# A change to a kernel

A Trainium2 kernel in Tile for eight cores. Each change is traced through the code before it is run; then its result is given, and at the end why.

## The inputs

From the reference program:

~~~python
kernel_name = 'mk_adaln_d1_jaxref_r8_7c9596'
~~~

The reference program's inputs, by name, type and shape, before any split over the cores:

~~~text
L0_attn_x: bfloat16 [4, 1024, 128]
L0_attn_W_q: bfloat16 [128, 128]
L0_attn_W_k: bfloat16 [128, 128]
L0_attn_W_v: bfloat16 [128, 128]
L0_attn_W_o: bfloat16 [128, 128]
L0_attn_gn_weight: bfloat16 [128]
L0_attn_gn_bias: bfloat16 [128]
L0_ffn_router_w: bfloat16 [8, 128]
L0_ffn_router_b: bfloat16 [8]
L0_ffn_w1: bfloat16 [8, 512, 128]
L0_ffn_b1: bfloat16 [8, 512]
L0_ffn_w2: bfloat16 [8, 128, 512]
L0_ffn_b2: bfloat16 [8, 128]
L0_ffn_ln_w: bfloat16 [128]
L0_ffn_ln_b: bfloat16 [128]
L0_c: bfloat16 [4, 128]
L0_wmod: bfloat16 [128, 768]
~~~

## The kernel

This version passes the check below. Lines that stand in the diff are not repeated here, as marked.

~~~python
import numpy as np
import ml_dtypes
import concourse.bass as bass
import concourse.tile as tile
from concourse import mybir
BF = mybir.dt.bfloat16
F32 = mybir.dt.float32
U32 = mybir.dt.uint32
ALU = mybir.AluOpType
ACT = mybir.ActivationFunctionType
ENG = mybir.EngineType
RG = [list(range(8))]
AX = ("core_a", "core_b", "hbm")
NH, DH, T = 16, 8, 512
def input_shard_spec():
    return {
        "L0_attn_x": (("core_a", "core_b"), "hbm", None),
        "L0_c": (("core_a", "core_b"), None),
        "L0_ffn_w1": (AX, None, None),
        "L0_ffn_w2": (AX, None, None),
    }
def _consts():
    gam = 1.0 - 2.0 ** (-5.0 - np.arange(NH, dtype=np.float64))
    gch = np.repeat(gam, DH)
    p = np.arange(128)
    i = np.arange(T)
    ident = np.eye(128)
    qtab = gch[:, None] ** i[None, :] / np.sqrt(DH)
    tok = (np.arange(4) * 128)[None, :, None] + p[:, None, None]
    vtab = gch[None, None, :] ** (-tok)
    mask = ((p % 64)[:, None] <= np.arange(64)[None, :]).astype(float)
    bd = (p[:, None] // 8 == p[None, :] // 8).astype(float)
    hm = ((p // 8) % 4)[:, None] == np.arange(4)[None, :]
    iota8 = np.broadcast_to(np.arange(8.0), (128, 8))
    zf = np.eye(128)
    zf[0, :] = -1.0
    zf[:, 0] = 0.0
    sel = np.zeros((128, 8, 128))
    sel[np.arange(8), np.arange(8), 0] = 1.0
    ca = np.concatenate([ident, mask, bd, iota8], 1).astype(ml_dtypes.bfloat16)
    cb = np.concatenate([qtab, vtab.reshape(128, 512)], 1).astype(ml_dtypes.bfloat16)
    bdg = bd * (gch**T)[:, None]
    cf = np.concatenate([bd / 16.0, bdg, hm.astype(float)], 1).astype(np.float32)
    cc = np.concatenate([zf, sel.reshape(128, 1024)], 1).astype(ml_dtypes.bfloat16)
    return ca, cb, cf, cc
def kernel(tc: tile.TileContext, ins: dict, outs: list) -> None:
    with tc.manual_schedule(
        engines={ENG.PE, ENG.DVE, ENG.Activation, ENG.Pool, ENG.SP}
    ):
        _body(tc, ins, outs)
def _body(tc, ins, outs):
    from contextlib import ExitStack
    nc = tc.nc
    x = ins["L0_attn_x"]
    out = outs[0]
    tabs = _consts()
    ca_d, cb_d, cf_d, cz_d = (
        nc.inline_tensor(t, name=f"tabs_{i}") for i, t in enumerate(tabs)
    )
    V, S_, PE, G = nc.vector, nc.scalar, nc.tensor, nc.gpsimd
    XAX = mybir.AxisListType.X
    with ExitStack() as es:
        pool = es.enter_context(tc.sbuf_pool(name="sb", bufs=1))
        work = es.enter_context(tc.sbuf_pool(name="wk", bufs=4))
        ps = es.enter_context(tc.psum_pool(name="ps", bufs=1))
        def sb(shape, dt, name):
            return pool.tile(shape, dt, name=name)
        def bank(b, shape, dt, name):
            return ps.tile(shape, dt, name=name, tag=f"bank{b}", bufs=1)
        w_mine = sb([128, 2, 512], BF, "w_mine")
        w1_all = sb([128, 8, 512], BF, "w1_all")
        w2_all = sb([128, 8, 512], BF, "w2_all")
        sx_mine = sb([128, 8], F32, "sx_mine")
        sx_all = sb([128, 18, 8], F32, "sx_all")
# ... lines 75 to 81 stand in the diff
        wn = sb([128, 4, 128], BF, "wn")
        cat = sb([128, 328], BF, "cat")
        cbt = sb([128, 1024], BF, "cbt")
        czt = sb([128, 1152], BF, "czt")
        cft = sb([128, 260], F32, "cft")
        rwn = sb([8, 128], BF, "rwn")
        c_col = sb([128, 1], BF, "c_col")
# ... lines 89 to 95 stand in the diff
        lnb = sb([128, 128], BF, "lnb")
        vz = sb([128, 4, 4, 128], BF, "vz")
        eps5 = sb([128, 1], F32, "eps5")
        eps12 = sb([128, 1], F32, "eps12")
        mhalf = sb([128, 2], F32, "mhalf")
        xn2 = sb([128, 4, 128], BF, "xn2")
        sink = sb([128, 1], F32, "sink")
        def col(ap):
            return ap.rearrange("o c -> c o")
        vpid = V.partition_id()
        pslot = V.snap((vpid & 6) + 9 - (vpid & 1) * 9)
        cc = es.enter_context(
            tc.collective(
# ... lines 109 to 117 stand in the diff
        sync = nc.sync
        sync.dma_start(out=x_own[:], in_=x[0].rearrange("(p n) c -> p n c", n=4))
        nc.scalar.dma_start(out=c_col[:], in_=col(ins["L0_c"][:, :]))
        sync.dma_start(out=cat[:], in_=ca_d[:, :])
        sync.dma_start(out=wmod[:], in_=ins["L0_wmod"][:, :])
        sync.dma_start(out=wn[:, 2, :], in_=ins["L0_attn_W_v"][:, :])
        sync.dma_start(out=wn[:, 1, :], in_=ins["L0_attn_W_k"][:, :])
        sync.dma_start(out=wn[:, 0, :], in_=ins["L0_attn_W_q"][:, :])
        sync.dma_start(
            out=w1n[:], in_=ins["L0_ffn_w1"][0].rearrange("(p f) h -> p f h", f=4)
        )
        G.dma_start(out=w2n[:], in_=ins["L0_ffn_w2"][0])
        G.dma_start(out=wn[:, 3, :], in_=ins["L0_attn_W_o"][:, :])
        G.dma_start(out=rwn[:], in_=ins["L0_ffn_router_w"][:, :])
        G.dma_start(out=gn_col[:, 0:1], in_=col(ins["L0_attn_gn_weight"][None, :]))
        G.dma_start(out=gn_col[:, 1:2], in_=col(ins["L0_attn_gn_bias"][None, :]))
        sync.dma_start(out=cbt[:], in_=cb_d[:, :])
        sync.dma_start(out=cft[:], in_=cf_d[:, :])
        sync.dma_start(out=czt[:], in_=cz_d[:, :])
        sync.dma_start(out=b1n[:], in_=ins["L0_ffn_b1"][:, :])
        sync.dma_start(
            out=lnw[:], in_=ins["L0_ffn_ln_w"][None, :].broadcast_to([128, 128])
        )
        sync.dma_start(
            out=lnb[:], in_=ins["L0_ffn_ln_b"][None, :].broadcast_to([128, 128])
# ... lines 143 to 152 stand in the diff
        gavg, bdg, hm = cft[:, 0:128], cft[:, 128:256], cft[:, 256:260]
        zf = czt[:, 0:128]
        def sel(e, k=8):
            return czt[0:k, 128 + 128 * e : 256 + 128 * e]
        wz = sb([128, 512], BF, "wz")
# ... lines 158 to 168 stand in the diff
        th = sb([128, 1], F32, "th")
        scf = sb([128, 1], F32, "scf")
        sc = sb([128, 2], BF, "sc")
        sc_rep = sb([128, 2, 128], BF, "sc_rep")
        st1 = sb([128, 4, 6], F32, "st1")
        mv1 = sb([128, 4, 2], F32, "mv1")
        rs1 = sb([128, 4], F32, "rs1")
        S_.activation(th[:], c_col[:], ACT.Tanh, scale=0.5)
        S_.activation(sink[:], sink[:], ACT.Sqrt)
        for n in range(3):
            V.bn_stats(st1[:, n, :], x_own[:, n, :])
        V.tensor_scalar(th[:], th[:], 0.5, 0.5, ALU.mult, ALU.add)
        V.bn_stats(st1[:, 3, :], x_own[:, 3, :])
        V.tensor_tensor(scf[:], th[:], c_col[:], ALU.mult)
        for n in range(2):
            V.bn_aggr(mv1[:, n, :], st1[:, n, :])
        V.tensor_copy(sc[:, 0:1], scf[:])
        for n in range(2, 4):
# ... lines 187 to 193 stand in the diff
        wt_ps = bank(0, [128, 384], BF, "wt_ps")
        w1_ps = bank(2, [128, 512], BF, "w1_ps")
        wT = sb([128, 384], BF, "wT")
        def mod_col(n, k):
            for j in range(2):
                PE.matmul(
                    mod_ps[:, n : n + 1], lhsT=wmod[:, k * 128 : (k + 1) * 128],
                    rhs=sc[:, j : j + 1], start=(j == 0), stop=(j == 1),
# ... lines 202 to 207 stand in the diff
        hT = sb([128, 512], BF, "hT")
        hTv = hT[:].rearrange("c (p n) -> c n p", n=4)
        V.reciprocal(rs1[:], rs1[:])
        xt = [bank(4 + h, [128, 2, 128], BF, f"xt{h}") for h in range(2)]
        for n in range(4):
            V.tensor_scalar(
                xn[:, n, :], x_own[:, n, :], mv1[:, n, 0:1], rs1[:, n : n + 1],
                ALU.subtract, ALU.mult,
            )
            PE.transpose(xt[n // 2][:, n % 2, :], xn[:, n, :], ident)
            if n == 0:
                V.tensor_copy(modc[:], mod_ps[:])
            if n == 1:
                V.tensor_scalar(modc[:, 1:4:2], modc[:, 1:4:2], 1.0, None, ALU.add)
        S_.copy(wT[:], wt_ps[:])
        S_.activation(hTv[:, 0:2, :], xt[0][:], ACT.Identity, bias=sa, scale=ca1)
# ... lines 224 to 233 stand in the diff
        k_ps = bank(7, [128, 4, 128], F32, "k_ps")
        for dst, o in ((v_ps, 256), (k_ps, 128)):
            for t in range(4):
                PE.matmul(
                    dst[:, t, :], lhsT=hT[:, t * 128 : (t + 1) * 128],
                    rhs=wT[:, o : o + 128], start=True, stop=True,
# ... lines 240 to 270 stand in the diff
            return bass.AP(
                tensor=zv.tensor, offset=zv.offset, ap=[list(zv.ap[0])] + mr + [[1, 8]]
            )
        for t in range(4):
            V.tensor_tensor(
                vz_view(t, 0, 128, "mr"),
                v_ps[:, t, :].rearrange("p (r m e) -> p m r e", r=4, m=4),
                vtab[:, t * 128 : (t + 1) * 128].rearrange(
                    "p (r m e) -> p m r e", r=4, m=4
                ),
                ALU.mult,
# ... lines 282 to 301 stand in the diff
        def scores(tp, r, b):
            sp = bank(b, [128, 512], F32, f"sc{tp}{r}")
            sc_ps[tp, r] = sp
            return sp
        def score_mm(tp, rs):
            for w in range(2):
                for r in rs:
                    for s in range(2):
                        c = 4 * tp + 2 * w + s
                        PE.matmul(
                            sc_ps[tp, r][64 * s : 64 * s + 64, w * 256 : w * 256 + 256],
                            lhsT=kT[32 * r : 32 * r + 32, c * 64 : c * 64 + 64],
                            rhs=qm[32 * r : 32 * r + 32, c, :, :],
                            start=True, stop=True,
                        )
        def score_copy(tp, r):
            S_.copy(Ar[:, 4 * tp + r, :], sc_ps[tp, r][:])
        def score_mask(tp, r, direct=False):
            src = sc_ps[tp, r][:] if direct else Ar[:, 4 * tp + r, :]
            V.tensor_tensor(
                A[r][:, 2 * tp : 2 * tp + 2].rearrange("p w m i -> p (w m) i"),
                src.rearrange("p (w i) -> p w i", i=64),
                mask[:, None, :].to_broadcast([128, 8, 64]),
# ... lines 325 to 331 stand in the diff
            PE.matmul(
                sts[c // 4][:, c % 4, :], lhsT=ktok[0:p1, t, :],
                rhs=vz_view(t, 0, p1, "rm"), start=start, stop=True,
                skip_group_check=True,
            )
        def states(c):
            for t in range(c // 2):
                st_mm(c, t, 128, c == 4 and t == 0)
            if c % 2:
                st_mm(c, c // 2, 64, False)
        for t in range(4):
            st_mm(0, t, 128, t == 0)
        for c in range(1, 4):
            states(c)
        V.tensor_tensor(stm[:], sts[0][:, 0, :], bdg, ALU.mult)
        V.tensor_reduce(
            sx_mine[:], stm[:].rearrange("p (h e) -> p e h", e=8), XAX, ALU.add
        )
        inc_x = cc.remote_dma_broadcast_einops(
            sx_all[:, 0:8, :], sx_mine[:], remote_sem=cc.sems[1],
# ... lines 352 to 392 stand in the diff
            bd.rearrange("p (h e) -> p h e", e=8),
# ... lines 394 to 404 stand in the diff
        wf = sb([128, 8, 512], BF, "wf")
        fb = {}
# ... lines 407 to 447 stand in the diff
        yT = sb([128, 512], BF, "yT")
        yTv = yT[:].rearrange("p (a t s i) -> p a s t i", a=2, s=2, i=64)
        for a, bs in enumerate(((5, 3), (6, 7))):
            for s in range(2):
                y[a, s] = bank(bs[s], [128, 2, 64], F32, f"y{a}{s}")
            values(2 * a)
            values(2 * a + 1)
            for s in range(2):
                PE.matmul(
                    y[a, s][:], lhsT=Sp[:], rhs=qv[:, a, s], start=False, stop=True,
                    skip_group_check=True,
                )
            for s in range(2):
                V.bn_stats(st2[:, 2 * a + s, :], y[a, s][:].rearrange("p t i -> p (t i)"))
                S_.copy(yTv[:, a, s], y[a, s][:])
# ... lines 463 to 471 stand in the diff
            ALU.mult, ALU.add,
        )
# ... lines 474 to 487 stand in the diff
            PE.matmul(
                gs[:], lhsT=gavg,
                rhs=st_all[:, bass.ds(pbase + k, 1), :].rearrange("p o f -> p (o f)"),
                start=(k == 0), stop=(k == 1),
            )
        gm = sb([128, 1], F32, "gm")
        nv = sb([128, 1], F32, "nv")
        rsg = sb([128, 1], F32, "rsg")
        V.tensor_copy(gm[:], gs[:, 0:1])
        V.scalar_tensor_tensor(nv[:], gm[:], gm[:], gs[:, 1:2], ALU.mult, ALU.subtract)
        S_.activation(rsg[:], nv[:], ACT.Sqrt, bias=eps5[:], scale=-1.0)
        V.reciprocal(rsg[:], rsg[:])
        ynT = sb([128, 512], BF, "ynT")
        V.tensor_scalar(ynT[:], yT[:], gm[:], rsg[:], ALU.subtract, ALU.mult)
        x2 = [bank(6 + h, [128, 2, 128], F32, f"x2_{h}") for h in range(2)]
        for h in range(2):
            PE.matmul(
                x2[h][:], lhsT=ident, rhs=x_own[:, 2 * h : 2 * h + 2, :],
                start=True, stop=False, skip_group_check=True,
            )
            PE.matmul(
# ... lines 509 to 514 stand in the diff
        PE.matmul(rr_ps[:, 128:136], lhsT=sel(0, 1), rhs=rb[:], start=False, stop=True)
        for n in range(4):
            PE.matmul(
                x2[n // 2][:, n % 2, :], lhsT=ynT[:, n::4], rhs=wog[:],
                start=False, stop=True, skip_group_check=True,
# ... lines 520 to 535 stand in the diff
        def ln2_apply(h):
            hs = slice(2 * h, 2 * h + 2)
            V.reciprocal(rs3[:, hs], rs3[:, hs])
            x2t = bank((5, 3)[h], [128, 2, 128], BF, f"x2t{h}")
            for n in (2 * h, 2 * h + 1):
                V.tensor_scalar(
                    xn2[:, n, 1:128], x2[h][:, n % 2, 1:128], mv3[:, n, 0:1],
# ... lines 543 to 579 stand in the diff
                        v[:], lhsT=g[:, f, w * 128 : (w + 1) * 128],
                        rhs=w2_all[:, e, f * 128 : (f + 1) * 128],
# ... lines 582 to 590 stand in the diff
                    )
                else:
                    V.scalar_tensor_tensor(
                        acc[:, n, :], vb[i, w][:], cw[:, n, e : e + 1], acc[:, n, :],
# ... lines 595 to 601 stand in the diff
        lg = bank(MISC, [128, 4, 8], F32, "lg")
        for n in range(4):
            PE.matmul(
                lg[:, n, :], lhsT=h2T[:, n, :], rhs=rrf[:, 128:136], start=True, stop=True
            )
        gs_.append(layer1(1))
        top = sb([128, 4, 8], F32, "top")
        tix = sb([128, 4, 8], U32, "tix")
        tif = sb([128, 4, 2], F32, "tif")
        dl = sb([128, 4, 1], F32, "dl")
        eq = sb([128, 2, 4, 8], F32, "eq")
        em = sb([128, 4, 8], F32, "em")
        ed = sb([128, 4, 8], F32, "ed")
        cwb = sb([128, 4, 8], BF, "cwb")
        for n in range(4):
            V.max(top[:, n, :], lg[:, n, :])
        V.tensor_tensor(dl[:], top[:, :, 0:1], top[:, :, 1:2], ALU.subtract)
        S_.activation(dl[:], dl[:], ACT.Tanh, scale=0.5)
        for n in range(4):
            V.max_index(tix[:, n, :], top[:, n, :], lg[:, n, :])
        V.tensor_copy(tif[:], tix[:, :, 0:2])
        for k in range(2):
            V.tensor_tensor(
                eq[:, k, :, :], iota8[:, None, :].to_broadcast([128, 4, 8]),
                tif[:, :, k : k + 1].to_broadcast([128, 4, 8]), ALU.is_equal,
            )
        V.tensor_tensor(ed[:], eq[:, 0], eq[:, 1], ALU.subtract)
        V.tensor_tensor(em[:], eq[:, 0], eq[:, 1], ALU.add)
        V.tensor_scalar(em[:], em[:], 0.5, None, ALU.mult)
        V.tensor_tensor(ed[:], ed[:], dl[:].to_broadcast([128, 4, 8]), ALU.mult)
        V.scalar_tensor_tensor(cw[:], ed[:], 0.5, em[:], ALU.mult, ALU.add)
        V.tensor_copy(cwb[:], cw[:])
        cc.wait_inc(cc.sems[2], inc_w2, acquire=[w2_all[:]])
        cwT = sb([8, 512], BF, "cwT")
        def cw_transpose():
            cwT_ps = bank(MISC, [8, 512], BF, "cwT_ps")
# ... lines 638 to 647 stand in the diff
                )
                PE.matmul(
                    i_ps[:, w, :], lhsT=cwT[:, n * 128 : (n + 1) * 128], rhs=b2n[:],
# ... lines 651 to 721 stand in the diff
~~~

## The check

Each version is built for the chip and then run in the instruction-level simulator with its race detector on. The run must end, and the outputs must be finite and agree with the reference within bounds. A version can fail by a data race, a semaphore race, a deadlock, NaN or inf, wrong values, a read of memory that it has not written, or a refusal by the build. The simulator fills memory that was never written with NaN and refuses most reads of bytes that still belong to an earlier tile. Tile gives a tile its slot at its first write; tiles of one tag take their slots in the order in which the code first writes them, while other ready work may be reordered; a deadlock over slots is found when the kernel is built.

## Change 1, to the kernel above

~~~diff
--- before.py
+++ after.py
@@ -75,7 +75,7 @@
         st_mine = sb([128, 2], F32, "st_mine")
         st_all = sb([128, 8, 2], F32, "st_all")
         o_mine = sb([128, 4, 128], BF, "o_mine")
-        o_all = [sb([128, 8, 256], BF, f"o_all{h}") for h in range(2)]
+        o_all = [sb([128, 8, k * 128], BF, f"o_all{k}{j}") for j, k in enumerate((2, 1, 1))]
         x_own = sb([128, 4, 128], BF, "x_own")
         w1n = sb([128, 4, 128], BF, "w1n")
         w2n = sb([128, 512], BF, "w2n")
@@ -89,7 +89,7 @@
         gn_col = sb([128, 2], BF, "gn_col")
         wmod = sb([128, 768], BF, "wmod")
         b1n = sb([8, 512], BF, "b1n")
-        b1p = sb([128, 4, 512], BF, "b1p")
+        b1p = sb([128, 3, 512], BF, "b1p")
         b2n = sb([8, 128], BF, "b2n")
         rb = sb([1, 8], BF, "rb")
         lnw = sb([128, 128], BF, "lnw")
@@ -109,9 +109,9 @@
                 replica_groups=RG,
                 shared_outs=[
                     w1_all[:], w2_all[:], sx_all[:, 0:8, :], st_all[:],
-                    o_all[0][:], o_all[1][:],
+                    o_all[0][:], o_all[1][:], o_all[2][:],
                 ],
-                sems=6,
+                sems=7,
             )
         )
         es.enter_context(nc.allow_non_contiguous_dma(reason="columns of 128"))
@@ -143,10 +143,6 @@
         )
         sync.dma_start(out=b2n[:], in_=ins["L0_ffn_b2"][:, :])
         sync.dma_start(out=rb[:], in_=ins["L0_ffn_router_b"][None, :])
-        G.memset(b1p[:], 0.0)
-        sync.dma_start(
-            out=b1p[0:1, :, :], in_=ins["L0_ffn_b1"][None, 4:8, :]
-        )
         ident, mask = cat[:, 0:128], cat[:, 128:192]
         bd, iota8 = cat[:, 192:320], cat[:, 320:328]
         qtab, vtab = cbt[:, 0:512], cbt[:, 512:1024]
@@ -158,11 +154,11 @@
         V.memset(wz[:], 0.0)
         V.memset(eps5[:], 1e-5)
         V.memset(sink[:], 0.0)
-        V.memset(vz[:], 0.0)
         V.memset(sx_all[:, 8:18, :], 0.0)
         V.memset(eps12[:], 1e-12)
         V.memset(mhalf[:], -0.5)
         V.memset(xn2[:, :, 0:1], 1.0)
+        G.memset(vz[:], 0.0)
         warm = bank(6, [128, 512], F32, "warm")
         for _ in range(6):
             PE.matmul(warm[:], lhsT=wz[:, 0:128], rhs=wz[:], start=True, stop=True)
@@ -187,7 +183,7 @@
             V.bn_aggr(mv1[:, n, :], st1[:, n, :])
         V.tensor_tensor(sc[:, 1:2], scf[:], sc[:, 0:1], ALU.subtract)
         S_.activation(rs1[:], mv1[:, :, 1], ACT.Sqrt, bias=eps5[:])
-        G.tensor_copy(sc_rep[:], sc[:, :, None].to_broadcast([128, 2, 128]))
+        V.tensor_copy(sc_rep[:], sc[:, :, None].to_broadcast([128, 2, 128]))
         mod_ps = bank(1, [128, 4], F32, "mod_ps")
         modc = sb([128, 4], F32, "modc")
         sa, ca1, sbm, cb1 = (modc[:, k : k + 1] for k in range(4))
@@ -202,6 +198,16 @@
                 )
         for n, k in enumerate((0, 1, 3, 4)):
             mod_col(n, k)
+        g_ps = bank(7, [128, 256], F32, "g_ps")
+        for n, k in enumerate((2, 5)):
+            for j in range(2):
+                PE.matmul(
+                    g_ps[:, n * 128 : (n + 1) * 128], lhsT=sc_rep[:, j, :],
+                    rhs=wmod[:, k * 128 : (k + 1) * 128], start=(j == 0), stop=(j == 1),
+                )
+        gsb = sb([128, 256], F32, "gsb")
+        owr = sb([128, 136], BF, "owr")
+        S_.copy(gsb[:], g_ps[:])
         for k in (2, 1, 0):
             PE.transpose(wt_ps[:, k * 128 : (k + 1) * 128], wn[:, k, :], ident)
         xn = sb([128, 4, 128], BF, "xn")
@@ -224,10 +230,26 @@
         V.tensor_scalar(hTv[:, 2:4, :], xt[1][:], ca1, sa, ALU.mult, ALU.add)
         for f in range(4):
             PE.transpose(w1_ps[:, f * 128 : (f + 1) * 128], w1n[:, f, :], ident)
+        o_ps = bank(3, [128, 136], BF, "o_ps")
+        PE.transpose(o_ps[:, 0:128], wn[:, 3, :], ident)
+        PE.transpose(o_ps[:, 128:136], rwn[:], ident[0:8, 0:8])
         S_.copy(w_mine[:, 0, :], w1_ps[:])
+        S_.copy(owr[:], o_ps[:])
+        gab = sb([128, 256], F32, "gab")
+        gsg = sb([128, 256], F32, "gsg")
+        ga, gb = gab[:, 0:128], gab[:, 128:256]
+        wo = sb([128, 128], BF, "wo")
+        wog = sb([128, 128], BF, "wog")
+        gnf = sb([128, 2], F32, "gnf")
+        gnb_rep = sb([128, 128], BF, "gnb_rep")
+        G.tensor_scalar(gab[:], gsb[:], -0.25, None, ALU.min)
         inc_w1 = cc.remote_dma_broadcast_einops(
             w1_all[:], w_mine[:, 0, :], remote_sem=cc.sems[0], repeat="R p f -> S p R f"
         )
+        G.tensor_scalar(gsg[:], gsb[:], 0.25, -0.25, ALU.max, ALU.add)
+        G.tensor_tensor(gab[:], gab[:], gsg[:], ALU.add)
+        G.tensor_scalar(gsg[:], gsb[:], 0.0, 0.5, ALU.is_ge, ALU.mult)
+        G.tensor_copy(gnf[:], gn_col[:])
         q_ps = bank(0, [128, 512], F32, "q_ps")
         kT_ps = bank(4, [128, 512], F32, "kT_ps")
         v_ps = bank(6, [128, 4, 128], F32, "v_ps")
@@ -240,31 +262,14 @@
                 )
         PE.matmul(q_ps[:], lhsT=wT[:, 0:128], rhs=hT[:], start=True, stop=True)
         PE.matmul(kT_ps[:], lhsT=wT[:, 128:256], rhs=hT[:], start=True, stop=True)
-        g_ps = bank(1, [128, 256], F32, "g_ps")
-        for n, k in enumerate((2, 5)):
-            for j in range(2):
-                PE.matmul(
-                    g_ps[:, n * 128 : (n + 1) * 128], lhsT=sc_rep[:, j, :],
-                    rhs=wmod[:, k * 128 : (k + 1) * 128], start=(j == 0), stop=(j == 1),
-                )
-        o_ps = bank(5, [128, 136], BF, "o_ps")
-        PE.transpose(o_ps[:, 0:128], wn[:, 3, :], ident)
-        PE.transpose(o_ps[:, 128:136], rwn[:], ident[0:8, 0:8])
-        w2_ps = bank(3, [128, 512], BF, "w2_ps")
-        for f in range(4):
-            PE.transpose(w2_ps[:, f * 128 : (f + 1) * 128], w2n[:, f::4], ident)
         qT = sb([128, 512], BF, "qT")
         kT = sb([128, 512], BF, "kT")
         ktok = sb([128, 4, 128], BF, "ktok")
-        gsb = sb([128, 256], F32, "gsb")
-        owr = sb([128, 136], BF, "owr")
         M = sb([128, 128], BF, "M")
         qm = sb([128, 8, 4, 64], BF, "qm")
         qTv = qT[:].rearrange("p (c i) -> p c i", i=64)
         S_.copy(ktok[:], k_ps[:])
-        S_.copy(gsb[:], g_ps[:])
         S_.copy(kT[:], kT_ps[:])
-        S_.copy(owr[:], o_ps[:])
         def vz_view(t, p0, p1, order):
             zv = vz[p0:p1, t, :, :].rearrange("p m f -> p (m f)")
             mr = [[136, 4], [32, 4]] if order == "mr" else [[32, 4], [136, 4]]
@@ -282,20 +287,8 @@
             )
         V.tensor_tensor(qT[:], q_ps[:], qtab, ALU.mult)
         S_.mul(qm[:, :, 3, :], qTv, hm[:, 3:4])
-        S_.copy(w_mine[:, 1, :], w2_ps[:])
         for m in range(3):
             V.tensor_scalar(qm[:, :, m, :], qTv, hm[:, m : m + 1], None, ALU.mult)
-        gab = sb([128, 256], F32, "gab")
-        gsg = sb([128, 256], F32, "gsg")
-        ga, gb = gab[:, 0:128], gab[:, 128:256]
-        wo = sb([128, 128], BF, "wo")
-        wog = sb([128, 128], BF, "wog")
-        gnf = sb([128, 2], F32, "gnf")
-        gnb_rep = sb([128, 128], BF, "gnb_rep")
-        G.tensor_copy(gnf[:], gn_col[:])
-        G.tensor_copy(gnb_rep[:], gn_col[:, 1:2].to_broadcast([128, 128]))
-        G.tensor_scalar(gsg[:], gsb[:], 0.25, -0.25, ALU.max, ALU.add)
-        G.tensor_scalar(gab[:], gsb[:], -0.25, None, ALU.min)
         A = [sb([128, 4, 4, 64], BF, f"a{r}") for r in range(4)]
         Ar = sb([128, 8, 512], BF, "Ar")
         sc_ps = {}
@@ -325,7 +318,6 @@
                 ALU.mult,
             )
         S = sb([128, 8, 128], BF, "S")
-        Sr = sb([128, 8, 128], BF, "Sr")
         stm = sb([128, 128], F32, "stm")
         sts = [bank(6, [128, 4, 128], F32, "stA"), bank(7, [128, 4, 128], F32, "stB")]
         def st_mm(c, t, p1, start):
@@ -352,41 +344,35 @@
             repeat="R p f -> S p R f",
         )
         G.tensor_tensor(gab[:], gab[:], gsg[:], ALU.add)
-        G.tensor_scalar(gsg[:], gsb[:], 0.0, 0.5, ALU.is_ge, ALU.mult)
-        G.tensor_tensor(gab[:], gab[:], gsg[:], ALU.add)
         G.tensor_tensor(wo[:], owr[:, 0:128], ga, ALU.mult)
         G.tensor_scalar(wog[:], wo[:], gnf[:, 0:1], None, ALU.mult)
-        inc_w2 = cc.remote_dma_broadcast_einops(
-            w2_all[:], w_mine[:, 1, :], remote_sem=cc.sems[2], repeat="R p f -> S p R f"
+        G.tensor_copy(gnb_rep[:], gn_col[:, 1:2].to_broadcast([128, 128]))
+        bdc = bd[:, None, :]
+        V.tensor_tensor(
+            S[:, 1:4, :], sts[0][:, 1:4, :], bdc.to_broadcast([128, 3, 128]), ALU.mult
         )
         for r, b in zip(range(4), (2, 1, 5, 3)):
             scores(0, r, b)
         score_mm(0, (0, 1, 2, 3))
-        S_.copy(Sr[:, 1:4, :], sts[0][:, 1:4, :])
+        scores(1, 0, 0)
+        scores(1, 1, 4)
+        score_mm(1, (0, 1))
         score_mask(0, 0, direct=True)
         for r in range(1, 4):
             score_copy(0, r)
         for c in range(4, 8):
             states(c)
-        scores(1, 0, 0)
-        scores(1, 1, 4)
-        score_mm(1, (0, 1))
         scores(1, 2, 2)
         scores(1, 3, 1)
         score_mm(1, (2, 3))
-        score_copy(1, 0)
-        S_.copy(Sr[:, 4:8, :], sts[1][:])
+        for r in range(4):
+            score_copy(1, r)
         for r in range(1, 4):
-            score_copy(1, r)
-        score_mask(0, 1)
+            score_mask(0, r)
         V.tensor_tensor(
-            S[:, 1:4, :], Sr[:, 1:4, :], bd[:, None, :].to_broadcast([128, 3, 128]),
-            ALU.mult,
-        )
-        score_mask(0, 2)
-        score_mask(0, 3)
+            S[:, 4:8, :], sts[1][:], bdc.to_broadcast([128, 4, 128]), ALU.mult
+        )
         Sp = sb([128, 128], BF, "Sp")
-        score_mask(1, 0)
         cc.wait_inc(cc.sems[1], inc_x, acquire=[sx_all[:, 0:8, :]])
         V.tensor_tensor(
             Sp[:].rearrange("p (h e) -> p h e", e=8),
@@ -394,11 +380,7 @@
             sx_all[:, bass.ds(pslot, 1), :].to_broadcast([128, 16, 8]),
             ALU.mult,
         )
-        V.tensor_tensor(
-            S[:, 4:8, :], Sr[:, 4:8, :], bd[:, None, :].to_broadcast([128, 4, 128]),
-            ALU.mult,
-        )
-        for r in range(1, 4):
+        for r in range(4):
             score_mask(1, r)
         S_.mul(M[:], zf, cb1)
         S_.copy(M[:, 0:1], sbm)
@@ -407,41 +389,43 @@
         def fold_mm(e, b):
             u = bank(b, [128, 512], F32, f"fold{e}")
             fb[e] = u
-            PE.matmul(u[:], lhsT=M[:], rhs=w1_all[:, e, :], start=True, stop=e >= 4)
-            if e < 4:
+            PE.matmul(u[:], lhsT=M[:], rhs=w1_all[:, e, :], start=True, stop=e >= 5)
+            if e < 5:
                 PE.matmul(
                     u[:].rearrange("p (f q) -> p f q", f=4), lhsT=sel(e),
                     rhs=b1n[:].rearrange("e (q f) -> e f q", f=4),
                     start=False, stop=True,
                 )
         def fold_out(e):
-            if e < 4:
+            if e < 5:
                 S_.copy(wf[:, e, :], fb[e][:])
             else:
                 V.tensor_tensor(
                     wf[:, e, :].rearrange("p (f q) -> p f q", f=4),
                     fb[e][:].rearrange("p (f q) -> p f q", f=4),
-                    b1p[:, e - 4, :].rearrange("p (q f) -> p f q", f=4),
+                    b1p[:, e - 5, :].rearrange("p (q f) -> p f q", f=4),
                     ALU.add,
                 )
         y = {}
         def values(t):
+            u = t % 2
             for s in range(2):
-                yt, u = y[t // 2, s], t % 2
                 c = 2 * t + s
-                cs = slice(c * 64, c * 64 + 64)
                 if c > 0:
                     PE.matmul(
-                        yt[:, u, :], lhsT=S[:, c, :], rhs=qT[:, cs],
+                        y[t // 2, s][:, u, :], lhsT=S[:, c, :],
+                        rhs=qT[:, c * 64 : c * 64 + 64],
                         start=(u == 0), stop=False, skip_group_check=True,
                     )
-                for m in range(4):
+            for m in range(4):
+                for s in range(2):
                     for r in range(4):
                         PE.matmul(
-                            yt[32 * r : 32 * r + 32, u, :],
+                            y[t // 2, s][32 * r : 32 * r + 32, u, :],
                             lhsT=vz[64 * s : 64 * s + 64, t, m, 32 * r : 32 * r + 32],
                             rhs=A[r][64 * s : 64 * s + 64, t, m, :],
-                            start=(c == 0 and m == 0), stop=False, skip_group_check=True,
+                            start=(t == 0 and s == 0 and m == 0), stop=False,
+                            skip_group_check=True,
                         )
         qv = qT[:].rearrange("p (a t s i) -> p a s t i", a=2, s=2, i=64)
         st2 = sb([128, 4, 6], F32, "st2")
@@ -463,9 +447,7 @@
             if a == 0:
                 cc.wait_inc(cc.sems[0], inc_w1, acquire=[w1_all[:]])
                 fold_mm(0, 0)
-                fold_mm(1, 4)
-                tpid = PE.partition_id()
-                pbase = PE.snap(tpid & 6)
+                fold_out(0)
         V.bn_aggr(st_mine[:], st2[:].rearrange("p s f -> p (s f)"))
         V.scalar_tensor_tensor(
             st_mine[:, 1:2], st_mine[:, 0:1], st_mine[:, 0:1], st_mine[:, 1:2],
@@ -474,14 +456,23 @@
         inc_s = cc.remote_dma_broadcast_einops(
             st_all[:], st_mine[:], remote_sem=cc.sems[3], repeat="R p f -> S p R f"
         )
-        fold_out(0)
-        fold_out(1)
         lwg = sb([128, 128], F32, "lwg")
         lbg = sb([128, 128], F32, "lbg")
+        fold_mm(1, 4)
+        w2_ps = bank(1, [128, 512], BF, "w2_ps")
+        for f in range(4):
+            PE.transpose(w2_ps[:, f * 128 : (f + 1) * 128], w2n[:, f::4], ident)
+        tpid = PE.partition_id()
+        pbase = PE.snap(tpid & 6)
+        fold_out(1)
+        S_.copy(w_mine[:, 1, :], w2_ps[:])
+        inc_w2 = cc.remote_dma_broadcast_einops(
+            w2_all[:], w_mine[:, 1, :], remote_sem=cc.sems[2], repeat="R p f -> S p R f"
+        )
         G.tensor_tensor(lwg[:], lnw[:], gb, ALU.mult)
         G.tensor_tensor(lbg[:], lnb[:], gb, ALU.mult)
-        fold_mm(2, 2)
-        fold_out(2)
+        G.memset(b1p[:], 0.0)
+        sync.dma_start(out=b1p[0:1, :, :], in_=ins["L0_ffn_b1"][None, 5:8, :])
         cc.wait_inc(cc.sems[3], inc_s, acquire=[st_all[:]])
         gs = bank(5, [128, 2], F32, "gs")
         for k in range(2):
@@ -509,6 +500,7 @@
                 x2[h][:], lhsT=gnb_rep[:], rhs=wo[:, None, :].to_broadcast([128, 2, 128]),
                 start=False, stop=False, skip_group_check=True,
             )
+        fold_mm(2, 2)
         rr_ps = bank(3, [128, 136], F32, "rr_ps")
         PE.matmul(rr_ps[:, 0:128], lhsT=M[:], rhs=ident, start=True, stop=True)
         PE.matmul(rr_ps[:, 128:136], lhsT=M[:], rhs=owr[:, 128:136], start=True, stop=False)
@@ -520,16 +512,19 @@
             )
         rrf = sb([128, 136], BF, "rrf")
         S_.copy(rrf[:], rr_ps[:])
-        fold_mm(3, 1)
+        fold_out(2)
+        fold_mm(3, 0)
+        fold_mm(4, 4)
         st3 = sb([128, 4, 6], F32, "st3")
         mv3 = sb([128, 4, 2], F32, "mv3")
         rs3 = sb([128, 4], F32, "rs3")
         h2T = sb([128, 4, 128], BF, "h2T")
         x2b = sb([128, 4, 128], F32, "x2b")
         def ln2_stats(h):
-            hs = slice(2 * h, 2 * h + 2)
             for n in (2 * h, 2 * h + 1):
                 V.bn_stats(st3[:, n, :], x2[h][:, n % 2, :])
+        def ln2_aggr(h):
+            hs = slice(2 * h, 2 * h + 2)
             for n in (2 * h, 2 * h + 1):
                 V.bn_aggr(mv3[:, n, :], st3[:, n, :])
             S_.activation(rs3[:, hs], mv3[:, hs, 1], ACT.Sqrt, bias=eps5[:])
@@ -543,37 +538,53 @@
                     rs3[:, n : n + 1], ALU.subtract, ALU.mult,
                 )
                 PE.transpose(x2t[:, n % 2, :], xn2[:, n, :], ident)
-            S_.copy(x2b[:, hs, :], x2[h][:])
-            V.tensor_copy(h2T[:, hs, :], x2t[:])
+            return x2t
+        def ln2_out(h, x2t):
+            V.tensor_copy(h2T[:, 2 * h : 2 * h + 2, :], x2t[:])
+        def x2_out(h):
+            S_.copy(x2b[:, 2 * h : 2 * h + 2, :], x2[h][:])
         ln2_stats(0)
+        ln2_aggr(0)
         ln2_stats(1)
+        x2t0 = ln2_apply(0)
+        ln2_aggr(1)
+        ln2_out(0, x2t0)
+        fold_out(3)
         S_.activation(sink[:], sink[:], ACT.Gelu)
-        fold_out(3)
-        ln2_apply(0)
+        fold_out(4)
         acc = sb([128, 4, 128], F32, "acc")
         cw = sb([128, 4, 8], F32, "cw")
         ring = (0, 4, 2, 1, 6)
         vbank = (5, 7)
         MISC = 3
-        order = [(h, e) for h in range(2) for e in range(8)]
+        groups = ((0, 1), (2,), (3,))
+        order = [(q, e) for q in range(3) for e in range(8)]
+        NS = len(order)
+        ring = (1, 2, 0, 4, 6)
+        slot = [0]
+        vbank = (5, 7)
+        MISC = 3
         def layer1(i):
-            h, e = order[i]
-            g = work.tile([128, 4, 256], BF, name="g", tag="g")
-            for k in range(2):
-                u = bank(ring[(2 * i + k) % 5], [128, 2, 256], F32, f"u{h}_{e}_{k}")
-                for j in range(2):
-                    f = 2 * k + j
+            q, e = order[i]
+            ns = groups[q]
+            k = len(ns)
+            g = work.tile([128, 4, 128 * k], BF, name="g", tag=f"g{k}")
+            for j in range(k):
+                u = bank(ring[slot[0] % 5], [128, 4 // k, 128 * k], F32, f"u{q}_{e}_{j}")
+                slot[0] += 1
+                fs = range(4 // k * j, 4 // k * (j + 1))
+                for f in fs:
                     PE.matmul(
-                        u[:, j, :], lhsT=wf[:, e, f * 128 : (f + 1) * 128],
-                        rhs=h2T[:, 2 * h : 2 * h + 2, :], start=True, stop=True,
+                        u[:, f - fs[0], :], lhsT=wf[:, e, f * 128 : (f + 1) * 128],
+                        rhs=h2T[:, ns[0] : ns[-1] + 1, :], start=True, stop=True,
                     )
-                S_.activation(g[:, 2 * k : 2 * k + 2, :], u[:], ACT.Gelu)
+                S_.activation(g[:, fs[0] : fs[-1] + 1, :], u[:], ACT.Gelu)
             return g
         vb = {}
         def layer2(i, g):
-            h, e = order[i]
-            for w in range(2):
-                v = bank(vbank[w], [128, 128], F32, f"v{h}_{e}_{w}")
+            q, e = order[i]
+            for w, n in enumerate(groups[q]):
+                v = bank(vbank[(i if q else w) % 2], [128, 128], F32, f"v{q}_{e}_{w}")
                 vb[i, w] = v
                 for f in range(4):
                     PE.matmul(
@@ -582,9 +593,8 @@
                         start=(f == 0), stop=(f == 3),
                     )
         def combine(i):
-            h, e = order[i]
-            for w in range(2):
-                n = 2 * h + w
+            q, e = order[i]
+            for w, n in enumerate(groups[q]):
                 if e == 0:
                     V.tensor_scalar(
                         acc[:, n, :], vb[i, w][:], cw[:, n, 0:1], None, ALU.mult
@@ -595,7 +605,9 @@
                         ALU.mult, ALU.add,
                     )
         gs_ = [layer1(0)]
-        ln2_apply(1)
+        x2_out(0)
+        ln2_out(1, ln2_apply(1))
+        x2_out(1)
         G.tensor_tensor(
             x2b[:], x2b[:], lbg[:, None, :].to_broadcast([128, 4, 128]), ALU.add
         )
@@ -638,10 +650,10 @@
             for n in range(4):
                 PE.transpose(cwT_ps[:, n * 128 : (n + 1) * 128], cwb[:, n, :], ident)
             V.tensor_copy(cwT[:], cwT_ps[:])
-        def residual(h):
-            i_ps = bank(MISC, [128, 2, 128], F32, f"i_ps{h}")
-            for w in range(2):
-                n = 2 * h + w
+        def residual(q):
+            ns = groups[q]
+            i_ps = bank(MISC, [128, len(ns), 128], F32, f"i_ps{q}")
+            for w, n in enumerate(ns):
                 PE.matmul(
                     i_ps[:, w, :], lhsT=h2T[:, n, :], rhs=rrf[:, 0:128],
                     start=True, stop=False,
@@ -651,71 +663,73 @@
                     start=False, stop=True,
                 )
             return i_ps
-        def add_residual(h, i_ps):
-            V.tensor_tensor(
-                acc[:, 2 * h : 2 * h + 2, :], acc[:, 2 * h : 2 * h + 2, :], i_ps[:],
-                ALU.add,
-            )
+        def add_residual(q, i_ps):
+            a = acc[:, groups[q][0] : groups[q][-1] + 1, :]
+            V.tensor_tensor(a, a, i_ps[:], ALU.add)
         st4 = sb([128, 4, 6], F32, "st4")
         mv4 = sb([128, 4, 2], F32, "mv4")
         rs4 = sb([128, 4], F32, "rs4")
         z = sb([128, 4, 128], F32, "z")
-        def finish_half(h):
-            hs = slice(2 * h, 2 * h + 2)
-            for n in (2 * h, 2 * h + 1):
+        def finish(q):
+            ns = groups[q]
+            hs = slice(ns[0], ns[-1] + 1)
+            for n in ns:
                 V.bn_stats(st4[:, n, :], acc[:, n, :])
-            for n in (2 * h, 2 * h + 1):
+            for n in ns:
                 V.bn_aggr(mv4[:, n, :], st4[:, n, :])
-            if h == 0:
+            if q < 2:
                 G.tensor_scalar(rs4[:, hs], mv4[:, hs, 1], 1e-12, None, ALU.add)
-                G.tensor_tensor(rs4[:, hs], rs4[:, hs], mhalf[:], ALU.pow)
+                G.tensor_tensor(rs4[:, hs], rs4[:, hs], mhalf[:, 0 : len(ns)], ALU.pow)
             else:
                 S_.activation(rs4[:, hs], mv4[:, hs, 1], ACT.Sqrt, bias=eps12[:])
-            for n in (2 * h, 2 * h + 1):
+            for n in ns:
                 V.scalar_tensor_tensor(
                     z[:, n, :], acc[:, n, :], mv4[:, n, 0:1], lwg[:],
                     ALU.subtract, ALU.mult,
                 )
-            if h == 1:
+            if q == 2:
                 V.reciprocal(rs4[:, hs], rs4[:, hs])
-        def send_half(h):
-            hs = slice(2 * h, 2 * h + 2)
-            for n in (2 * h, 2 * h + 1):
+        def send(q):
+            ns = groups[q]
+            for n in ns:
                 V.scalar_tensor_tensor(
                     o_mine[:, n, :], z[:, n, :], rs4[:, n : n + 1], x2b[:, n, :],
                     ALU.mult, ALU.add,
                 )
             return cc.remote_dma_broadcast_einops(
-                o_all[h][:], o_mine[:, hs, :].rearrange("p n c -> p (n c)"),
-                remote_sem=cc.sems[4 + h], repeat="R p f -> S p R f",
-            )
-        def store_half(h, inc):
-            cc.wait_inc(cc.sems[4 + h], inc, acquire=[o_all[h][:]])
-            dst = out[:, :, :].flatten().rearrange(
-                "(r p h f) -> p r h f", r=8, p=128, h=2
-            )
-            sync.dma_start(out=dst[:, :, h, :], in_=o_all[h][:])
-        inc0 = None
-        for i in range(16):
-            h, e = order[i]
+                o_all[q][:], o_mine[:, ns[0] : ns[-1] + 1, :].rearrange("p n c -> p (n c)"),
+                remote_sem=cc.sems[4 + q], repeat="R p f -> S p R f",
+            )
+        def store(q, inc):
+            cc.wait_inc(cc.sems[4 + q], inc, acquire=[o_all[q][:]])
+            dst = out[:, :, :].flatten().rearrange("(r p n f) -> p r n f", r=8, p=128, n=4)
+            ns = groups[q]
+            sync.dma_start(
+                out=dst[:, :, ns[0] : ns[-1] + 1, :],
+                in_=o_all[q][:].rearrange("p r (n f) -> p r n f", f=128),
+            )
+        incs = {}
+        for i in range(NS):
+            q, e = order[i]
             layer2(i, gs_[i])
-            if i < 4:
-                fold_mm(4 + i, MISC)
-                fold_out(4 + i)
-            if i == 4:
+            if i < 3:
+                fold_mm(5 + i, MISC)
+            if i == 3:
                 cw_transpose()
-            if i in (6, 9):
-                i_ps = residual(h)
+            if (q, e) in ((0, 6), (1, 4), (2, 4)):
+                i_ps = residual(q)
             combine(i)
-            if i in (6, 9):
-                add_residual(h, i_ps)
-            if i == 7:
-                finish_half(0)
-            if i == 9:
-                inc0 = send_half(0)
-            if i + 2 < 16:
+            if i < 3:
+                fold_out(5 + i)
+            if (q, e) in ((0, 6), (1, 4), (2, 4)):
+                add_residual(q, i_ps)
+            if e == 7:
+                finish(q)
+            if e == 3 and q > 0:
+                incs[q - 1] = send(q - 1)
+            if i + 2 < NS:
                 gs_.append(layer1(i + 2))
-        finish_half(1)
-        inc1 = send_half(1)
-        store_half(0, inc0)
-        store_half(1, inc1)
+                gs_.append(layer1(i + 2))
+        incs[2] = send(2)
+        for q in range(3):
+            store(q, incs[q])
~~~

### Trace

1. Hunks in order.
- `o_all` becomes three tiles of 256, 128 and 128 columns. `b1p` shrinks to 3 rows. `shared_outs` gains one entry and `sems` becomes 7.
- The early `b1p` memset and DMA leave; the `vz` memset moves to `G`; `sc_rep` moves to `V`.
- `g_ps` moves to bank 7 and `o_ps` to bank 3, both earlier. The gate arithmetic on `G` is split around the w1 broadcast.
- `Sr` goes, and `S` is masked straight from `sts`. Score order changes.
- Folds 0..4 use `sel(e)`, and 5..7 use `b1p[:, e - 5]`. The `values` loops are swapped.
- `w2_ps` moves to bank 1, with the w2 broadcast later. `b1p` is filled after it.
- `fold_mm` 2, 3 and 4 go to banks 2, 0 and 4. LN2 is split into stats, aggr, apply and out.
- `groups = ((0, 1), (2,), (3,))` gives 24 items. Pool tags are `g2` and `g1` (bufs 4), with ring `(1, 2, 0, 4, 6)`.
- Residual, finish, send and store go by group. The main loop is rewritten and its tail changes.

2. Gate values: does the split keep the sum? `gab = min(gsb, -0.25)`, then `gsg = max(gsb, 0.25) - 0.25`, then `gab += gsg`, then `gsg = (gsb >= 0) * 0.5`. The kept later line `G.tensor_tensor(gab[:], gab[:], gsg[:], ALU.add)` adds the last term before `wo` reads `ga`. The same three terms are summed. `gsb` is an SBUF copy made by `S_.copy(gsb[:], g_ps[:])`, so Pool touches no PSUM.

3. Early PSUM. `g_ps` in bank 7 is read by `S_.copy(gsb...)` before `k_ps` is first written there. `o_ps` in bank 3 is read by `S_.copy(owr...)` before the bank-3 scores. `w2_ps` in bank 1 follows score (1,3), which `score_copy(1, r)` has emptied. `S` reads one PSUM input (`sts`) and one SBUF input (`bdc`), which respects the Trainium skill's PSUM page: a VectorE instruction may take at most one tensor input from PSUM.

4. `b1p`: rows 0..2 hold experts 5, 6 and 7 through `ins["L0_ffn_b1"][None, 5:8, :]`, shape [1,3,512] against `b1p[0:1, :, :]`. The memset precedes the DMA, and `fold_out(5)` comes later. Index `e - 5` runs 0..2. Folds 0..4 take the bias through `sel(e)`, whose table has 8 entries. This agrees.

5. `values`: the start flag is set for t=0, s=0, m=0 on each of four quadrants. For s=1 at t=0 the first matmul is the c=1 state term with `start=(u == 0)`, true, covering all partitions of `y[0,1]`. For t=2, c=4 and c=5 start in the same way. For t=1, u=1 and nothing restarts. The state term still precedes the m loop, so no partial sum is cleared.

6. Banks before the loop: `fold_mm(3, 0)` and `fold_mm(4, 4)` are emptied by `fold_out(3)` and `fold_out(4)`. `layer1(0)` takes banks 1 and 2, and `layer1(1)` takes 0 and 4. Bank 6 (`x2_0`) is emptied by `x2_out(0)`. This closes.

7. Loop tail. The hunk leaves the context line `gs_.append(layer1(i + 2))` and adds the same line again. Is the header consistent with both standing there? The replaced groups net to +2 lines, which is 71 to 73, so both calls are in the new text. Both are inside `if i + 2 < NS:`.

8. Contents of `gs_`: entries 0 and 1 are items 0 and 1. Trip i=0 adds item 2 twice (entries 2, 3), i=1 adds item 3 twice (4, 5), i=2 item 4 twice (6, 7), i=3 item 5 twice (8, 9), and i=4 item 6 twice (10, 11). `layer2(i, gs_[i])` therefore pairs entry 3 (hidden state of expert 2) with `w2_all` of expert 3, and entry 4 (item 3) with expert 4. Middle trip i=8 (q=1) reads entry 8, item 5 of group 0, and its columns 0:128 fit the 256-wide tile, so no shape error stops it. Last trip i=23 reads entry 23, which is item 12. Run to the end, this gives wrong values.

9. Can it run to the end? Tag `g2` has 4 slots. Entry j reuses the slot of entry j-4, which is read by `layer2(j-4)` in trip j-4. Entry j is written in trip (j-2)//2.
- j=6: trip 2, needs layer2(2) of the same trip, issued earlier. Fine.
- j=7: trip 2, needs layer2(3). ACT waits at the Gelu, while PE may still finish entry 7's matmuls and enter trip 3. Released.
- j=8: trip 3, needs layer2(4). PE fills u banks for 8.0, 8.1, 9.0 and 9.1, four of the five ring banks, and reaches layer2(4). Released.

10. j=9: ACT waits at the first Gelu into entry 9 for entry 5's slot, freed after `layer2(5, gs_[5])` in trip 5. PE, after layer2(4), still has entries 10 and 11 of trip 4 to issue. From 9.0 the ring gives 9.0, 9.1, 10.0, 10.1 and 11.0 five distinct banks. Matmul group 11.1 needs the bank of 9.0, whose only reader is the blocked Gelu. `layer2(5)` stands behind 11.1 on PE. So ACT waits on PE and PE waits on ACT.

11. Could the scheduler lift `layer2(5)` over 11.1? `tc.manual_schedule` names all five engines, PE and Activation among them, so their order is taken as the code's order. The `bank(...)` u tiles have `bufs=1` and give no further slack. If PE were reordered, step 8's mismatch would remain. DVE does not break the cycle: combine(4) reads only v tiles.

12. Remaining places. `send(q - 1)` at e=3 follows `finish` at e=7. `residual` at (0,6) follows `cw_transpose` at i=3. Semaphores 4..6 lie inside `sems=7`. `mhalf[:, 0 : len(ns)]` matches its operand. No further fault.

13. Ranking: the slot and ring cycle of step 10 is found at build or stops the run, before any output exists. The mispaired experts of step 8 would be seen only if it did not close. The forecast is a deadlock, with wrong values as the alternative.

Verdict before the run: it deadlocks (chance of passing: 2 in 100).

### Result

The version deadlocked.

~~~text
concourse.bass_interp.DeadlockException: Deadlock detected!
Tile g_835 (needed by I-839, InstActivation from kernel.py::581) is waiting for a slot of tag 'g2' of pool 'wk' (bufs=4); all of that tag's slots are held by g_766, g_790, g_799, g_826.
Tile u0_6_1_870 (needed by I-871, InstMatmult from kernel.py::577) is waiting for a slot of tag 'bank4' of pool 'ps' (bufs=1); all of that tag's slots are held by u0_5_0_836.
If the tiles on a line above must be live at the same time, raise bufs= for their tag or give some of them another tag.
Core 0, ins I-843, InstActivation from kernel.py::581 deadlocked waiting for instruction I-839, InstActivation from kernel.py::581 to start in instruction I-843
Core 0, ins I-860, InstActivation from kernel.py::581 deadlocked waiting for instruction I-843, InstActivation from kernel.py::581 to start in instruction I-860
Core 0, ins I-872, InstMatmult from kernel.py::577 deadlocked waiting for instruction I-871, InstMatmult from kernel.py::577 to start in instruction I-872
Core 0, ins I-873, InstActivation from kernel.py::581 deadlocked waiting for instruction I-871, InstMatmult from kernel.py::577 to complete in instruction I-873
Core 0, ins I-873, InstActivation from kernel.py::581 deadlocked waiting for instruction I-872, InstMatmult
~~~

## Trying a fix

Step 10 found this. `g_835` is entry 9, waiting for one of the four `g2` slots held by entries 5 to 8; `u0_6_1_870` is matmul group 11.1, waiting for `bank4`, held by entry 9's `u0_5_0_836`. The repeated `gs_.append(layer1(i + 2))` causes both.

~~~diff
--- before.py
+++ after.py
@@ -730,5 +730,4 @@
             if i + 2 < NS:
                 gs_.append(layer1(i + 2))
-                gs_.append(layer1(i + 2))
         incs[2] = send(2)
         for q in range(3):
~~~

With one append per trip, entry j is item j. Only two entries are ahead of `layer2`, which fits four slots of `g2` or `g1` and the five ring banks, and each hidden state meets its own expert's `w2_all`. The patch adds no tile. What remains is a second fault hidden by the deadlock, in the moved PSUM banks or the new groups; the printed orders show none. Chance of passing: 90 in 100.

The patched version passed the check.

The run confirms that the kernel with a single append passes, though it was not run on a chip. The patch cures the fault: each item is staged once, and `gs_[i]` is item i again. It gives up no overlap that the loop could use and no part of the new groups. Raising `bufs` would be no other place to mend, since the wrong experts would remain. No run tested the other hunks singly.

## Why change 1 failed

The deciding rule, from the message and the check's text, is that a tile waits while all slots of its tag are held. The code's order on PE then puts the releasing `layer2` behind the blocked matmul.

Before the change, one `gs_.append(layer1(i + 2))` per trip against one `layer2(i, gs_[i])` protected these lines: entry i + 2 reused the slot of entry i - 2, already read.

On a chip. The build stops while the instructions are being ordered, so no program exists and nothing reaches a chip.

The trace in hindsight. The forecast was right. Steps 9 and 10 decided it, and the message bears them out.

Step 11 has one false phrase: "combine(4) reads only v tiles". `combine` also reads `cw[:, n, e : e + 1]` and `acc[:, n, :]`; none is a `g` or `u` tile, so the cycle stands.

Step 11 also inferred from `tc.manual_schedule` that PE keeps code order; the builder's body is not printed, and the result agrees with that inference.

The wrong values of step 8, where entry 3 (item 2) meets expert 3, follow from the same line, but no run reached them.

To carry over. When a software-pipelined loop that stages tiles ahead is rewritten, count the appends and the consumers per trip, then check the lead against the tag's `bufs` and the PSUM ring in the order the engine issues them.
